# Deeper product ring and longer sum lag, with the quad half-sums split between GpSimd adds and accumulating DMAs, and the hot one-hot buffer moved into x_quad

A Trainium2 kernel in raw Bass, reviewed for correctness before it was run.

## The reference

~~~python
import numpy as np
import jax
import jax.numpy as jnp
def _softmax(x, axis=-1):
    return jax.nn.softmax(x, axis=axis)
def _gelu(x):
    return jax.nn.gelu(x, approximate=True)
def _silu(x):
    return jax.nn.silu(x)
def _sigmoid(x):
    return jax.nn.sigmoid(x)
def _layernorm(x, axis=-1, eps=1e-05):
    m = jnp.mean(x, axis=axis, keepdims=True)
    v = jnp.var(x, axis=axis, keepdims=True)
    return (x - m) / jnp.sqrt(v + eps)
def _scatter_add(tgt, idx, src, axis=0):
    return tgt.at[idx].add(src)
def _segment_sum(src, seg, n):
    return jax.ops.segment_sum(src, seg, n)
kernel_name = 'mk_dlrm_tower_d1_rec_r8_2623c5'
def setup_inputs(seed: int=0):
    np.random.seed(seed)
    _w = jnp.asarray
    def _rec_inputs():
        import jax
        import jax.numpy as jnp
        _tk = jax.random.key(seed)
        dense_ctx = jax.random.normal(jax.random.fold_in(_tk, 190), (512, 16), jnp.float32)
        ids = jnp.stack([jax.random.randint(jax.random.fold_in(_tk, 200 + f), (512,), 0, v, jnp.int32) for f, v in enumerate([125000, 12500, 1000, 1000, 1000, 125000, 1250, 12500, 1250, 12500, 12500, 125000, 1000, 12500, 1250, 12500, 1250, 1000, 1250, 1250, 1250, 1250, 1250, 1250, 1000, 1250, 12500, 1000, 1000, 1000, 1250, 1250, 1000, 1000, 1000, 1000, 1000, 1000, 1250, 1250])], axis=1)
        tbl_0 = 0.05 * jax.random.normal(jax.random.fold_in(_tk, 500 + 0), (125000, 64), jnp.float32)
        tbl_1 = 0.05 * jax.random.normal(jax.random.fold_in(_tk, 500 + 1), (12500, 64), jnp.float32)
        tbl_2 = 0.05 * jax.random.normal(jax.random.fold_in(_tk, 500 + 2), (1000, 64), jnp.float32)
        tbl_3 = 0.05 * jax.random.normal(jax.random.fold_in(_tk, 500 + 3), (1000, 64), jnp.float32)
        tbl_4 = 0.05 * jax.random.normal(jax.random.fold_in(_tk, 500 + 4), (1000, 64), jnp.float32)
        tbl_5 = 0.05 * jax.random.normal(jax.random.fold_in(_tk, 500 + 5), (125000, 64), jnp.float32)
        tbl_6 = 0.05 * jax.random.normal(jax.random.fold_in(_tk, 500 + 6), (1250, 64), jnp.float32)
        tbl_7 = 0.05 * jax.random.normal(jax.random.fold_in(_tk, 500 + 7), (12500, 64), jnp.float32)
        tbl_8 = 0.05 * jax.random.normal(jax.random.fold_in(_tk, 500 + 8), (1250, 64), jnp.float32)
        tbl_9 = 0.05 * jax.random.normal(jax.random.fold_in(_tk, 500 + 9), (12500, 64), jnp.float32)
        tbl_10 = 0.05 * jax.random.normal(jax.random.fold_in(_tk, 500 + 10), (12500, 64), jnp.float32)
        tbl_11 = 0.05 * jax.random.normal(jax.random.fold_in(_tk, 500 + 11), (125000, 64), jnp.float32)
        tbl_12 = 0.05 * jax.random.normal(jax.random.fold_in(_tk, 500 + 12), (1000, 64), jnp.float32)
        tbl_13 = 0.05 * jax.random.normal(jax.random.fold_in(_tk, 500 + 13), (12500, 64), jnp.float32)
        tbl_14 = 0.05 * jax.random.normal(jax.random.fold_in(_tk, 500 + 14), (1250, 64), jnp.float32)
        tbl_15 = 0.05 * jax.random.normal(jax.random.fold_in(_tk, 500 + 15), (12500, 64), jnp.float32)
        tbl_16 = 0.05 * jax.random.normal(jax.random.fold_in(_tk, 500 + 16), (1250, 64), jnp.float32)
        tbl_17 = 0.05 * jax.random.normal(jax.random.fold_in(_tk, 500 + 17), (1000, 64), jnp.float32)
        tbl_18 = 0.05 * jax.random.normal(jax.random.fold_in(_tk, 500 + 18), (1250, 64), jnp.float32)
        tbl_19 = 0.05 * jax.random.normal(jax.random.fold_in(_tk, 500 + 19), (1250, 64), jnp.float32)
        tbl_20 = 0.05 * jax.random.normal(jax.random.fold_in(_tk, 500 + 20), (1250, 64), jnp.float32)
        tbl_21 = 0.05 * jax.random.normal(jax.random.fold_in(_tk, 500 + 21), (1250, 64), jnp.float32)
        tbl_22 = 0.05 * jax.random.normal(jax.random.fold_in(_tk, 500 + 22), (1250, 64), jnp.float32)
        tbl_23 = 0.05 * jax.random.normal(jax.random.fold_in(_tk, 500 + 23), (1250, 64), jnp.float32)
        tbl_24 = 0.05 * jax.random.normal(jax.random.fold_in(_tk, 500 + 24), (1000, 64), jnp.float32)
        tbl_25 = 0.05 * jax.random.normal(jax.random.fold_in(_tk, 500 + 25), (1250, 64), jnp.float32)
        tbl_26 = 0.05 * jax.random.normal(jax.random.fold_in(_tk, 500 + 26), (12500, 64), jnp.float32)
        tbl_27 = 0.05 * jax.random.normal(jax.random.fold_in(_tk, 500 + 27), (1000, 64), jnp.float32)
        tbl_28 = 0.05 * jax.random.normal(jax.random.fold_in(_tk, 500 + 28), (1000, 64), jnp.float32)
        tbl_29 = 0.05 * jax.random.normal(jax.random.fold_in(_tk, 500 + 29), (1000, 64), jnp.float32)
        tbl_30 = 0.05 * jax.random.normal(jax.random.fold_in(_tk, 500 + 30), (1250, 64), jnp.float32)
        tbl_31 = 0.05 * jax.random.normal(jax.random.fold_in(_tk, 500 + 31), (1250, 64), jnp.float32)
        tbl_32 = 0.05 * jax.random.normal(jax.random.fold_in(_tk, 500 + 32), (1000, 64), jnp.float32)
        tbl_33 = 0.05 * jax.random.normal(jax.random.fold_in(_tk, 500 + 33), (1000, 64), jnp.float32)
        tbl_34 = 0.05 * jax.random.normal(jax.random.fold_in(_tk, 500 + 34), (1000, 64), jnp.float32)
        tbl_35 = 0.05 * jax.random.normal(jax.random.fold_in(_tk, 500 + 35), (1000, 64), jnp.float32)
        tbl_36 = 0.05 * jax.random.normal(jax.random.fold_in(_tk, 500 + 36), (1000, 64), jnp.float32)
        tbl_37 = 0.05 * jax.random.normal(jax.random.fold_in(_tk, 500 + 37), (1000, 64), jnp.float32)
        tbl_38 = 0.05 * jax.random.normal(jax.random.fold_in(_tk, 500 + 38), (1250, 64), jnp.float32)
        tbl_39 = 0.05 * jax.random.normal(jax.random.fold_in(_tk, 500 + 39), (1250, 64), jnp.float32)
        _rk = jax.random.fold_in(_tk, 7)
        W_top1 = 0.0354441 * jax.random.normal(jax.random.fold_in(_tk, 801), (796, 512), jnp.float32)
        W_top2 = 0.0441942 * jax.random.normal(jax.random.fold_in(_tk, 802), (512, 256), jnp.float32)
        W_top3 = 0.0625 * jax.random.normal(jax.random.fold_in(_tk, 803), (256, 1), jnp.float32)
        b_top1 = jnp.zeros((512,), jnp.float32)
        b_top2 = jnp.zeros((256,), jnp.float32)
        return (dense_ctx, ids, tbl_0, tbl_1, tbl_2, tbl_3, tbl_4, tbl_5, tbl_6, tbl_7, tbl_8, tbl_9, tbl_10, tbl_11, tbl_12, tbl_13, tbl_14, tbl_15, tbl_16, tbl_17, tbl_18, tbl_19, tbl_20, tbl_21, tbl_22, tbl_23, tbl_24, tbl_25, tbl_26, tbl_27, tbl_28, tbl_29, tbl_30, tbl_31, tbl_32, tbl_33, tbl_34, tbl_35, tbl_36, tbl_37, tbl_38, tbl_39, W_top1, b_top1, W_top2, b_top2, W_top3)
    dense_ctx, ids, tbl_0, tbl_1, tbl_2, tbl_3, tbl_4, tbl_5, tbl_6, tbl_7, tbl_8, tbl_9, tbl_10, tbl_11, tbl_12, tbl_13, tbl_14, tbl_15, tbl_16, tbl_17, tbl_18, tbl_19, tbl_20, tbl_21, tbl_22, tbl_23, tbl_24, tbl_25, tbl_26, tbl_27, tbl_28, tbl_29, tbl_30, tbl_31, tbl_32, tbl_33, tbl_34, tbl_35, tbl_36, tbl_37, tbl_38, tbl_39, W_top1, b_top1, W_top2, b_top2, W_top3 = _rec_inputs()
    def _L0_rec_setup():
        import jax, jax.numpy as jnp
        import numpy as np
        def _pair_indices(num_fields):
            i_idx, j_idx = np.triu_indices(num_fields, k=1)
            return (jnp.asarray(i_idx), jnp.asarray(j_idx))
        key = jax.random.key(seed)
        k1, k2 = jax.random.split(key)
        B, F, D = (256, 40, 64)
        P = F * (F - 1) // 2
        x = jax.random.normal(k1, (B, F, D), dtype=jnp.float32)
        W = jax.random.normal(k2, (P, D, D), dtype=jnp.float32) * (1.0 / np.sqrt(D))
        return {'x': x, 'W': W}
    _L0_rec_all = _L0_rec_setup()
    _L0_rec_in = {k: v for k, v in _L0_rec_all.items() if k in ('W',)}
    del _L0_rec_all
    return {'dense_ctx': dense_ctx, 'ids': ids, 'tbl_0': tbl_0, 'tbl_1': tbl_1, 'tbl_2': tbl_2, 'tbl_3': tbl_3, 'tbl_4': tbl_4, 'tbl_5': tbl_5, 'tbl_6': tbl_6, 'tbl_7': tbl_7, 'tbl_8': tbl_8, 'tbl_9': tbl_9, 'tbl_10': tbl_10, 'tbl_11': tbl_11, 'tbl_12': tbl_12, 'tbl_13': tbl_13, 'tbl_14': tbl_14, 'tbl_15': tbl_15, 'tbl_16': tbl_16, 'tbl_17': tbl_17, 'tbl_18': tbl_18, 'tbl_19': tbl_19, 'tbl_20': tbl_20, 'tbl_21': tbl_21, 'tbl_22': tbl_22, 'tbl_23': tbl_23, 'tbl_24': tbl_24, 'tbl_25': tbl_25, 'tbl_26': tbl_26, 'tbl_27': tbl_27, 'tbl_28': tbl_28, 'tbl_29': tbl_29, 'tbl_30': tbl_30, 'tbl_31': tbl_31, 'tbl_32': tbl_32, 'tbl_33': tbl_33, 'tbl_34': tbl_34, 'tbl_35': tbl_35, 'tbl_36': tbl_36, 'tbl_37': tbl_37, 'tbl_38': tbl_38, 'tbl_39': tbl_39, 'W_top1': W_top1, 'b_top1': b_top1, 'W_top2': W_top2, 'b_top2': b_top2, 'W_top3': W_top3, 'L0_rec_W': _L0_rec_in['W']}
def reference(dense_ctx, ids, tbl_0, tbl_1, tbl_2, tbl_3, tbl_4, tbl_5, tbl_6, tbl_7, tbl_8, tbl_9, tbl_10, tbl_11, tbl_12, tbl_13, tbl_14, tbl_15, tbl_16, tbl_17, tbl_18, tbl_19, tbl_20, tbl_21, tbl_22, tbl_23, tbl_24, tbl_25, tbl_26, tbl_27, tbl_28, tbl_29, tbl_30, tbl_31, tbl_32, tbl_33, tbl_34, tbl_35, tbl_36, tbl_37, tbl_38, tbl_39, W_top1, b_top1, W_top2, b_top2, W_top3, L0_rec_W):
    import jax
    import jax.numpy as jnp
    def _L0_rec_ref(x, W):
        import jax, jax.numpy as jnp
        import numpy as np
        def _pair_indices(num_fields):
            i_idx, j_idx = np.triu_indices(num_fields, k=1)
            return (jnp.asarray(i_idx), jnp.asarray(j_idx))
        B, F, D = x.shape
        i_idx, j_idx = _pair_indices(F)
        vi = x[:, i_idx, :]
        vj = x[:, j_idx, :]
        viW = jnp.einsum('bpd,pde->bpe', vi, W)
        out = jnp.einsum('bpe,bpe->bp', viW, vj)
        return out
    e = jnp.stack([tbl_0[ids[:, 0]], tbl_1[ids[:, 1]], tbl_2[ids[:, 2]], tbl_3[ids[:, 3]], tbl_4[ids[:, 4]], tbl_5[ids[:, 5]], tbl_6[ids[:, 6]], tbl_7[ids[:, 7]], tbl_8[ids[:, 8]], tbl_9[ids[:, 9]], tbl_10[ids[:, 10]], tbl_11[ids[:, 11]], tbl_12[ids[:, 12]], tbl_13[ids[:, 13]], tbl_14[ids[:, 14]], tbl_15[ids[:, 15]], tbl_16[ids[:, 16]], tbl_17[ids[:, 17]], tbl_18[ids[:, 18]], tbl_19[ids[:, 19]], tbl_20[ids[:, 20]], tbl_21[ids[:, 21]], tbl_22[ids[:, 22]], tbl_23[ids[:, 23]], tbl_24[ids[:, 24]], tbl_25[ids[:, 25]], tbl_26[ids[:, 26]], tbl_27[ids[:, 27]], tbl_28[ids[:, 28]], tbl_29[ids[:, 29]], tbl_30[ids[:, 30]], tbl_31[ids[:, 31]], tbl_32[ids[:, 32]], tbl_33[ids[:, 33]], tbl_34[ids[:, 34]], tbl_35[ids[:, 35]], tbl_36[ids[:, 36]], tbl_37[ids[:, 37]], tbl_38[ids[:, 38]], tbl_39[ids[:, 39]]], axis=1)
    z = _L0_rec_ref(e, L0_rec_W)
    z = z.reshape(z.shape[0], -1)
    h = jnp.concatenate([z, dense_ctx], axis=1)
    h = jnp.maximum(h @ W_top1 + b_top1, 0.0)
    h = jnp.maximum(h @ W_top2 + b_top2, 0.0)
    y = h @ W_top3
    return y
_drawn_inputs = setup_inputs
def setup_inputs(seed=0):
    import zlib
    import numpy as np
    out = dict(_drawn_inputs(seed))
    spreads = {'b_top1': (0.0, 0.1), 'b_top2': (0.0, 0.1)}
    factors = {}
    for name, (base, spread) in spreads.items():
        noise = np.random.default_rng([zlib.crc32(name.encode()), seed]).standard_normal(out[name].shape)
        drawn = base * np.exp(spread * noise) if base else spread * noise
        out[name] = jnp.asarray(drawn.astype(out[name].dtype))
    for name, factor in factors.items():
        out[name] = (out[name] * factor).astype(out[name].dtype)
    return out
~~~

## The kernel before

This version passed the check below.

~~~python
from contextlib import ExitStack
import concourse.bass as bass
from concourse import mybir
F32 = mybir.dt.float32
I32 = mybir.dt.int32
ALU = mybir.AluOpType
ACT = mybir.ActivationFunctionType
ROWS = 128
BANK = 512
FIELDS = 40
DIM = 64
BATCH = 512
DENSE = 16
CHUNKS = BATCH // ROWS
UNITS = FIELDS // 2
QUAD = 32
ROUND = 4
DUO_SLOTS = 3
PROD_ROUNDS = 4
PROD_SLOTS = PROD_ROUNDS * ROUND
LAG = 2
GATHER_SLOTS = 4
W_SLOTS = 8
PAIRED = 12
QUADS = (UNITS - PAIRED) // 2
BLOCK_ROUNDS = QUAD // 4
DENSE_AT = 104
GATHERS_A_ROUND = 2
def pair_index(i, j):
    return i * FIELDS - i * (i + 1) // 2 + (j - i - 1)
HOT_FIELDS = [2, 3, 4, 12]
HOT_UNITS = len(HOT_FIELDS) // 2
LANES = 125
HOT_SLOTS = 3
FIELD_ORDER = HOT_FIELDS + [f for f in range(FIELDS) if f not in HOT_FIELDS]
def fields_of(u):
    return FIELD_ORDER[2 * u], FIELD_ORDER[2 * u + 1]
class Plan:
    def __init__(self):
        pairs = []
        for u in range(PAIRED):
            pairs += [("pair", k, u) for k in range(u)]
            if u % 2:
                pairs.append(("own", u - 1, u))
        assert len(pairs) % ROUND == 0
        self.rounds = [pairs[i:i + ROUND] for i in range(0, len(pairs), ROUND)]
        self.quad_start = []
        inside = []
        for c in range(QUADS):
            u = PAIRED + 2 * c
            self.quad_start.append(len(self.rounds))
            inside += [("pair", u, u + 1), ("own", u, u + 1)]
            if len(inside) == ROUND:
                self.rounds.append(inside)
                inside = []
            for k in range(0, u, 2):
                self.rounds.append([("low", k, c), ("low", k + 1, c), ("high", k, c), ("high", k + 1, c)])
        assert not inside
        self.duos = [d for r in self.rounds for d in r]
        self.blocks = -(-len(self.rounds) // BLOCK_ROUNDS)
        self.tail_rows = 4 * (len(self.rounds) - BLOCK_ROUNDS * (self.blocks - 1))
        self.first_shared = self.quad_start[1] - 2
        self.added = [r for r in range(self.first_shared, len(self.rounds), 2) if self.is_quad(r)]
    def is_quad(self, r):
        return self.rounds[r][0][0] == "low"
    def first_round(self, u):
        if u >= PAIRED:
            return self.quad_start[(u - PAIRED) // 2]
        return next(d for d, duo in enumerate(self.duos) if u in duo[1:]) // ROUND
    def transposed_at(self, u):
        if u >= PAIRED:
            return ROUND * (self.first_round(u) - 2 + u % 2)
        return next(d for d, duo in enumerate(self.duos) if u in duo[1:])
    def tile_pairs(self, d, half):
        kind, k, c = self.duos[d]
        if kind == "own":
            a, b = fields_of(c if half else k)
            return ((b, a, slice(0, DIM)), None) if half else (None, (a, b, slice(0, DIM)))
        i = fields_of(k)[half]
        if kind == "pair":
            return tuple((i, j, slice(0, DIM)) for j in fields_of(c))
        part = slice(0, DIM // 2) if kind == "low" else slice(DIM // 2, DIM)
        u = PAIRED + 2 * c
        return tuple((i, j, part) for j in fields_of(u) + fields_of(u + 1))
    def place(self, d, half):
        r, n = divmod(d, ROUND)
        row = 4 * (r % BLOCK_ROUNDS)
        if not self.is_quad(r):
            row += 2 * (n // 2)
        return r // BLOCK_ROUNDS, 2 * (n % 2) + half, row
def dlrm_tower(nc, ids, hot_ids, lane_rows, tables, w1_in, w2_in, head_in, dense_in, w_in, identity, selector, out):
    plan = Plan()
    NBLK = plan.blocks
    H1 = w1_in.shape[2]
    H2 = w2_in.shape[2]
    M1, M2 = H1 // ROWS, H2 // ROWS
    TAIL_K = DENSE_AT + DENSE
    with ExitStack() as ctx:
        def sb(name, shape, dt=F32):
            return ctx.enter_context(nc.sbuf_tensor(name, shape, dt))
        def psum(name, shape):
            return ctx.enter_context(nc.psum_tensor(name, shape, F32))
        def sem(name):
            return ctx.enter_context(nc.semaphore(name))
        ids_sb = sb("ids_sb", [ROWS, CHUNKS, FIELDS], I32)
        ident = sb("ident", [ROWS, ROWS])
        select = sb("select", [ROWS, 2, 2 * QUAD])
        per_lane = lane_rows.shape[1]
        hot_ids_sb = sb("hot_ids_sb", [LANES, HOT_UNITS, 2, BATCH], I32)
        lane_rows_sb = sb("lane_rows_sb", [LANES, per_lane])
        hot_tables = sb("hot_tables", [LANES, HOT_UNITS, 2, per_lane * DIM])
        hot = sb("hot", [LANES, HOT_SLOTS, 2, BATCH])
        gathered = sb("gathered", [ROWS, GATHER_SLOTS, CHUNKS, 2 * DIM])
        x = sb("x", [ROWS, UNITS, BATCH])
        x_quad = sb("x_quad", [ROWS, 2 * QUADS, BATCH])
        w = sb("w", [ROWS, W_SLOTS, ROUND, ROWS])
        prod = sb("prod", [ROWS, PROD_SLOTS, 2, BATCH])
        zT = sb("zT", [ROWS, NBLK, BATCH])
        w1 = sb("w1", [ROWS, NBLK, H1])
        w2 = sb("w2", [ROWS, M1, H2])
        head = sb("head", [ROWS, M1 + 2 * M2])
        y_row = sb("y_row", [1, BATCH])
        h1 = [prod[:, m // 2, m % 2, :] for m in range(M1)]
        h2 = [prod[:, M1 // 2 + m // 2, m % 2, :] for m in range(M2)]
        b1, b2, w3 = head[:, 0:M1], head[:, M1:M1 + M2], head[:, M1 + M2:M1 + 2 * M2]
        y_ps = psum("y_ps", [ROWS, DUO_SLOTS, 2, BANK])
        z_ps = psum("z_ps", [ROWS, BANK])
        t_ps = psum("t_ps", [ROWS, BANK])
        h1_ps = [t_ps[:, :], y_ps[:, 0, 0, :], y_ps[:, 0, 1, :], y_ps[:, 1, 0, :]]
        h2_ps = [y_ps[:, 1, 1, :], y_ps[:, 2, 0, :]]
        out_ps = y_ps[0:1, 2, 1, :]
        assert M1 == len(h1_ps) and M2 == len(h2_ps)
        ids_loaded = sem("ids_loaded")
        ident_loaded = sem("ident_loaded")
        select_loaded = sem("select_loaded")
        head_loaded = sem("head_loaded")
        w1_loaded = sem("w1_loaded")
        dense_loaded = sem("dense_loaded")
        lane_rows_loaded = sem("lane_rows_loaded")
        hot_ids_loaded = [sem(f"hot_ids_loaded{u}") for u in range(HOT_UNITS)]
        hot_tables_loaded = [sem(f"hot_tables_loaded{u}") for u in range(HOT_UNITS)]
        hot_ready = sem("hot_ready")
        hot_used = sem("hot_used")
        w_loaded = [sem(f"w_loaded{s}") for s in range(W_SLOTS)]
        unit_gathered = [sem(f"unit_gathered{s}") for s in range(GATHER_SLOTS)]
        unit_transposed = sem("unit_transposed")
        x_ready = sem("x_ready")
        quad_ready = sem("quad_ready")
        y_ready = sem("y_ready")
        prod_ready = sem("prod_ready")
        added = [sem(f"added{s}") for s in range(2)]
        summed = sem("summed")
        z_saved = sem("z_saved")
        tail_saved = sem("tail_saved")
        h1_summed = sem("h1_summed")
        h1_ready = sem("h1_ready")
        h2_summed = sem("h2_summed")
        h2_ready = sem("h2_ready")
        out_summed = sem("out_summed")
        out_ready = sem("out_ready")
        out_stored = sem("out_stored")
        block = ctx.enter_context(nc.Block())
        @block.sync
        def _(sp):
            sp.dma_start(ids_sb[:, :, :], ids).then_inc(ids_loaded, 16)
            for u in range(HOT_UNITS):
                sp.dma_start(hot_ids_sb[:, u, :, :],
                             hot_ids[u:u + 1, :, :].broadcast_to([LANES, 2, BATCH])).then_inc(hot_ids_loaded[u], 16)
            sp.dma_start(ident[:, :], identity).then_inc(ident_loaded, 16)
            for r in range(len(plan.rounds)):
                slot = r % W_SLOTS
                if r == 2:
                    sp.wait_ge(x_ready, 1)
                if r >= W_SLOTS:
                    sp.wait_ge(y_ready, ROUND * (r - W_SLOTS + 1))
                sp.dma_start(w[:, slot, :, :], w_in[:, ROUND * r:ROUND * (r + 1), :]).then_inc(w_loaded[slot], 16)
            sp.wait_ge(out_ready, 1)
            sp.dma_start(out.rearrange("b o -> o b"), y_row[:, :]).then_inc(out_stored, 16)
            sp.wait_ge(out_stored, 16)
        @block.gpsimd
        def _(pool):
            pool.wait_ge(ids_loaded, 16)
            def gather(g):
                u, part = divmod(g, 2 * CHUNKS)
                s, c = divmod(part, CHUNKS)
                f = fields_of(u)[s]
                slot = u % GATHER_SLOTS
                if part == 0 and u >= HOT_UNITS + GATHER_SLOTS:
                    pool.wait_ge(unit_transposed, u - HOT_UNITS - GATHER_SLOTS + 1)
                nc.gpsimd.indirect_dma_start(
                    gathered[:, slot, c, s * DIM:(s + 1) * DIM], None, tables[f][:, :],
                    bass.IndirectOffsetOnAxis(ap=ids_sb[:, c, f:f + 1], axis=0),
                ).then_inc(unit_gathered[slot], 16)
            gathers = 2 * CHUNKS * UNITS
            g = 2 * CHUNKS * HOT_UNITS
            while g < 2 * CHUNKS * (PAIRED + 4):
                gather(g)
                g += 1
            for r in range(plan.first_shared, len(plan.rounds)):
                for _ in range(GATHERS_A_ROUND):
                    if g < gathers:
                        gather(g)
                        g += 1
                if r in plan.added:
                    for n in range(2):
                        low = (ROUND * r + n) % PROD_SLOTS
                        high = low + 2
                        pool.wait_ge(prod_ready, ROUND * r + n + 3)
                        pool.dma_start(prod[:, low, :, :], prod[:, high, :, :],
                                       accum_op=ALU.add).then_inc(added[plan.added.index(r) % 2], 16)
        @block.scalar
        def _(act):
            act.dma_start(lane_rows_sb[:, :], lane_rows).then_inc(lane_rows_loaded, 16)
            for u in range(HOT_UNITS):
                for s, f in enumerate(fields_of(u)):
                    act.dma_start(hot_tables[:, u, s, :],
                                  tables[f].rearrange("(p q) e -> p (q e)", q=per_lane)).then_inc(
                                      hot_tables_loaded[u], 16)
            act.dma_start(select[:, :, :], selector).then_inc(select_loaded, 16)
            act.dma_start(head[:, :], head_in).then_inc(head_loaded, 16)
            act.dma_start(zT[DENSE_AT:TAIL_K, NBLK - 1, :], dense_in).then_inc(dense_loaded, 16)
            def save_x(u):
                if u < HOT_UNITS:
                    act.wait_ge(hot_used, per_lane * (u + 1))
                else:
                    act.wait_ge(unit_transposed, u - HOT_UNITS + 1)
                nc.scalar.copy(x[:, u, :], t_ps[:, :]).then_inc(x_ready, 1)
                if u >= PAIRED:
                    act.wait_ge(x_ready, u + 1)
                    for s in range(2):
                        for h in range(2):
                            n = 2 * (u % 2) + s
                            last = nc.scalar.copy(x_quad[n * QUAD:(n + 1) * QUAD, u - PAIRED - u % 2 + h, :],
                                                  x[s * DIM + h * QUAD:s * DIM + (h + 1) * QUAD, u, :])
                    last.then_inc(quad_ready, 1)
            def save_z(b):
                act.wait_ge(summed, BLOCK_ROUNDS * (b + 1))
                nc.scalar.copy(zT[:, b, :], z_ps[:, :]).then_inc(z_saved, 1)
            for r in range(len(plan.rounds)):
                for d in range(ROUND * r, ROUND * (r + 1)):
                    for u in range(UNITS):
                        if plan.transposed_at(u) == d:
                            save_x(u)
                if r == 12:
                    act.dma_start(w1[:, :, :], w1_in).then_inc(w1_loaded, 16)
                    act.dma_start(w2[:, :, :], w2_in).then_inc(w1_loaded, 16)
                if (r - LAG) % BLOCK_ROUNDS == BLOCK_ROUNDS - 1 and r >= LAG:
                    save_z((r - LAG) // BLOCK_ROUNDS)
            act.wait_ge(summed, len(plan.rounds))
            nc.scalar.copy(zT[0:3 * QUAD, NBLK - 1, :], z_ps[0:3 * QUAD, :]).then_inc(z_saved, 1)
            act.wait_ge(head_loaded, 16)
            for m in range(M1):
                act.wait_ge(h1_summed, m + 1)
                nc.scalar.activation(h1[m], h1_ps[m], ACT.Relu, bias=b1[:, m:m + 1]).then_inc(h1_ready, 1)
            for m in range(M2):
                act.wait_ge(h2_summed, m + 1)
                nc.scalar.activation(h2[m], h2_ps[m], ACT.Relu, bias=b2[:, m:m + 1]).then_inc(h2_ready, 1)
            act.wait_ge(out_summed, 1)
            nc.scalar.copy(y_row[:, :], out_ps).then_inc(out_ready, 1)
        @block.vector
        def _(dve):
            dve.wait_ge(lane_rows_loaded, 16)
            for u in range(HOT_UNITS):
                dve.wait_ge(hot_ids_loaded[u], 16)
                for q in range(per_lane):
                    n = per_lane * u + q
                    if n >= HOT_SLOTS:
                        dve.wait_ge(hot_used, n - HOT_SLOTS + 1)
                    nc.vector.tensor_scalar(hot[:, n % HOT_SLOTS, :, :], hot_ids_sb[:, u, :, :],
                                            lane_rows_sb[:, q:q + 1], None, ALU.is_equal).then_inc(hot_ready, 1)
            have = {"x": 0, "quads": 0}
            for d, (kind, k, c) in enumerate(plan.duos):
                r = d // ROUND
                if kind in ("low", "high"):
                    if c >= have["quads"]:
                        have["quads"] = c + 1
                        dve.wait_ge(quad_ready, 2 * have["quads"])
                    n = 2 * c if kind == "low" else 2 * c + 1
                    factor = x_quad[:, n:n + 1, :].broadcast_to([ROWS, 2, BATCH])
                else:
                    if c >= have["x"]:
                        have["x"] = c + 1
                        dve.wait_ge(x_ready, have["x"])
                    if kind == "own":
                        factor = x[:, k:k + 2, :]
                    else:
                        factor = x[:, c:c + 1, :].broadcast_to([ROWS, 2, BATCH])
                dve.wait_ge(y_ready, d + 1)
                if d % ROUND == 0 and r >= PROD_ROUNDS:
                    dve.wait_ge(summed, r - PROD_ROUNDS + 1)
                nc.vector.tensor_tensor(prod[:, d % PROD_SLOTS, :, :], y_ps[:, d % DUO_SLOTS, :, :], factor,
                                        ALU.mult).then_inc(prod_ready, 1)
            dve.wait_ge(summed, len(plan.rounds))
            nc.vector.tensor_copy(zT[3 * QUAD:3 * QUAD + plan.tail_rows, NBLK - 1, :],
                                  z_ps[3 * QUAD:3 * QUAD + plan.tail_rows, :]).then_inc(tail_saved, 1)
        @block.tensor
        def _(pe):
            def pick_unit(u):
                pe.wait_ge(hot_tables_loaded[u], 32)
                if u:
                    pe.wait_ge(x_ready, u)
                for q in range(per_lane):
                    n = per_lane * u + q
                    pe.wait_ge(hot_ready, n + 1)
                    for s in range(2):
                        last = nc.tensor.matmul(t_ps[s * DIM:(s + 1) * DIM, :],
                                                hot_tables[:, u, s, q * DIM:(q + 1) * DIM],
                                                hot[:, n % HOT_SLOTS, s, :], start=q == 0, stop=q == per_lane - 1)
                    last.then_inc(hot_used, 1)
            def transpose_unit(u):
                turn = (u - HOT_UNITS) // GATHER_SLOTS + 1
                pe.wait_ge(unit_gathered[u % GATHER_SLOTS], 16 * 2 * CHUNKS * turn)
                pe.wait_ge(x_ready, u)
                for c in range(CHUNKS):
                    last = nc.tensor.transpose(t_ps[:, c * ROWS:(c + 1) * ROWS],
                                               gathered[:, u % GATHER_SLOTS, c, :], ident[:, :])
                last.then_inc(unit_transposed, 1)
            have = {"x": 0}
            def interact(d):
                kind, k, c = plan.duos[d]
                r = d // ROUND
                if d % ROUND == 0:
                    pe.wait_ge(w_loaded[r % W_SLOTS], 16 * (r // W_SLOTS + 1))
                need = (c if kind == "own" else k) + 1
                if need > have["x"]:
                    pe.wait_ge(x_ready, need)
                    have["x"] = need
                if d >= DUO_SLOTS:
                    pe.wait_ge(prod_ready, d - DUO_SLOTS + 1)
                for half in range(2):
                    rows = slice(half * DIM, half * DIM + DIM)
                    u = k + half if kind == "own" else k
                    last = nc.tensor.matmul(y_ps[:, d % DUO_SLOTS, half, :], w[rows, r % W_SLOTS, d % ROUND, :],
                                            x[rows, u, :], start=True, stop=True)
                last.then_inc(y_ready, 1)
            def sum_round(r):
                b, _, row = plan.place(ROUND * r, 0)
                quad = plan.is_quad(r)
                if row == 0 and b:
                    pe.wait_ge(z_saved, b)
                closes = row == QUAD - 4 or r == len(plan.rounds) - 1
                if r in plan.added:
                    turn, slot = divmod(plan.added.index(r), 2)
                    pe.wait_ge(added[slot], 32 * (turn + 1))
                    duos = range(ROUND * r, ROUND * r + 2)
                else:
                    pe.wait_ge(prod_ready, ROUND * (r + 1))
                    duos = range(ROUND * r, ROUND * (r + 1))
                for d in duos:
                    for half in range(2):
                        _, q, row = plan.place(d, half)
                        last = nc.tensor.matmul(z_ps[q * QUAD:(q + 1) * QUAD, :],
                                                select[:, 1 if quad else 0, QUAD - row:2 * QUAD - row],
                                                prod[:, d % PROD_SLOTS, half, :],
                                                start=(r % BLOCK_ROUNDS == 0 and d < ROUND * r + 2),
                                                stop=closes and d >= duos[-1] - 1)
                last.then_inc(summed, 1)
            def layer1(m, blocks):
                for b in blocks:
                    rows = slice(0, TAIL_K if b == NBLK - 1 else ROWS)
                    last = nc.tensor.matmul(h1_ps[m], w1[rows, b, m * ROWS:(m + 1) * ROWS], zT[rows, b, :],
                                            start=(b == 0), stop=(b == NBLK - 1))
                return last
            pe.wait_ge(ident_loaded, 16)
            for r in range(len(plan.rounds)):
                for d in range(ROUND * r, ROUND * (r + 1)):
                    for u in range(UNITS):
                        if plan.transposed_at(u) == d:
                            if u < HOT_UNITS:
                                pick_unit(u)
                            else:
                                transpose_unit(u)
                    interact(d)
                if r == LAG:
                    pe.wait_ge(select_loaded, 16)
                if r >= LAG:
                    sum_round(r - LAG)
            sum_round(len(plan.rounds) - LAG)
            pe.wait_ge(w1_loaded, 32)
            pe.wait_ge(z_saved, NBLK - 1)
            layer1(0, range(NBLK - 1))
            for r in range(len(plan.rounds) - LAG + 1, len(plan.rounds)):
                sum_round(r)
            for m in range(1, M1):
                layer1(m, range(NBLK - 1))
            pe.wait_ge(dense_loaded, 16)
            pe.wait_ge(z_saved, NBLK)
            pe.wait_ge(tail_saved, 1)
            for m in range(M1):
                layer1(m, [NBLK - 1]).then_inc(h1_summed, 1)
            for m in range(M2):
                for k in range(M1):
                    if m == 0:
                        pe.wait_ge(h1_ready, k + 1)
                    last = nc.tensor.matmul(h2_ps[m], w2[:, k, m * ROWS:(m + 1) * ROWS], h1[k],
                                            start=(k == 0), stop=(k == M1 - 1))
                last.then_inc(h2_summed, 1)
            pe.wait_ge(head_loaded, 16)
            for k in range(M2):
                pe.wait_ge(h2_ready, k + 1)
                last = nc.tensor.matmul(out_ps, w3[:, k:k + 1], h2[k], start=(k == 0), stop=(k == M2 - 1))
            last.then_inc(out_summed, 1)
def kernel(**inputs):
    import numpy as np
    import concourse.bacc as bacc
    from concourse.bass_utils import run_bass_kernel_spmd
    plan = Plan()
    identity = np.eye(ROWS, dtype=np.float32)
    selector = np.zeros((ROWS, 2, 2 * QUAD), np.float32)
    for e in range(ROWS):
        selector[e, 0, QUAD + e // DIM] = 1.0
        selector[e, 1, QUAD + e // QUAD] = 1.0
    W = np.asarray(inputs["L0_rec_W"])
    w_rows = np.zeros((ROWS, len(plan.duos), ROWS), np.float32)
    W_top1 = np.asarray(inputs["W_top1"])
    w1_rows = np.zeros((ROWS, plan.blocks, W_top1.shape[1]), np.float32)
    for d in range(len(plan.duos)):
        for half in range(2):
            b, q, row = plan.place(d, half)
            for side, pair in enumerate(plan.tile_pairs(d, half)):
                if pair is None:
                    continue
                i, j, part = pair
                p = pair_index(min(i, j), max(i, j))
                n = part.stop - part.start
                w_rows[half * DIM:(half + 1) * DIM, d, side * n:(side + 1) * n] = (W[p] if i < j else W[p].T)[:, part]
                w1_rows[q * QUAD + row + side, b] = W_top1[p]
    pairs = FIELDS * (FIELDS - 1) // 2
    w1_rows[DENSE_AT:DENSE_AT + DENSE, plan.blocks - 1] = W_top1[pairs:]
    def by_rows(a):
        a = np.asarray(a)
        return a.reshape(-1, ROWS, a.shape[-1] if a.ndim > 1 else 1).transpose(1, 0, 2)
    w2_rows = by_rows(inputs["W_top2"])
    head = np.concatenate([by_rows(inputs[n])[:, :, 0] for n in ("b_top1", "b_top2", "W_top3")], axis=1)
    nc = bacc.Bacc("TRN2", target_bir_lowering=False, num_devices=1)
    arrays = {}
    def given(name, array):
        array = np.ascontiguousarray(array)
        arrays[name] = array
        return nc.dram_tensor(name, array.shape, mybir.dt.from_np(array.dtype), kind="ExternalInput").ap()
    hot_rows = inputs[f"tbl_{HOT_FIELDS[0]}"].shape[0]
    lane_rows = np.arange(hot_rows, dtype=np.float32).reshape(LANES, -1)
    hot_ids = np.asarray(inputs["ids"])[:, HOT_FIELDS].T.reshape(HOT_UNITS, 2, BATCH)
    tables = [given(f"in_tbl_{f}", inputs[f"tbl_{f}"]) for f in range(FIELDS)]
    ids = given("ids_rows", np.asarray(inputs["ids"]).reshape(CHUNKS, ROWS, FIELDS).transpose(1, 0, 2))
    out = nc.dram_tensor("out_0", (BATCH, 1), F32, kind="ExternalOutput").ap()
    dlrm_tower(nc, ids, given("hot_ids", hot_ids), given("lane_rows", lane_rows), tables, given("w1_rows", w1_rows), given("w2_rows", w2_rows), given("head_rows", head),
               given("dense_rows", np.asarray(inputs["dense_ctx"]).T), given("w_rows", w_rows),
               given("identity", identity), given("selector", selector), out)
    r = run_bass_kernel_spmd(nc, [arrays], core_ids=[0])
    return r.results[0]["out_0"]
~~~

## The change

The product ring grows from four rounds to five and the selector sums trail the interactions by three rounds, so that more low/high half-sums can be done off the TensorE. While embedding gathers are still being issued, two rounds in three are summed by accumulating DMAs; after that, rounds alternate between a GpSimd `tensor_tensor` and a DMA. Space for the larger ring comes from placing the one-hot buffer `hot` in the later columns of `x_quad` and cutting the weight ring to six slots. The wait for the identity moves to the first transpose, so the hot-unit matmuls can start sooner.

~~~diff
--- before.py
+++ after.py
@@ -15,13 +15,13 @@
 UNITS = FIELDS // 2
 QUAD = 32
 ROUND = 4
 DUO_SLOTS = 3
-PROD_ROUNDS = 4
+PROD_ROUNDS = 5
 PROD_SLOTS = PROD_ROUNDS * ROUND
-LAG = 2
+LAG = 3
 GATHER_SLOTS = 4
-W_SLOTS = 8
+W_SLOTS = 6
 PAIRED = 12
 QUADS = (UNITS - PAIRED) // 2
 BLOCK_ROUNDS = QUAD // 4
 DENSE_AT = 104
@@ -59,9 +59,21 @@
         self.duos = [d for r in self.rounds for d in r]
         self.blocks = -(-len(self.rounds) // BLOCK_ROUNDS)
         self.tail_rows = 4 * (len(self.rounds) - BLOCK_ROUNDS * (self.blocks - 1))
         self.first_shared = self.quad_start[1] - 2
-        self.added = [r for r in range(self.first_shared, len(self.rounds), 2) if self.is_quad(r)]
+        self.added_by_pool = []
+        self.added_by_dma = []
+        shared = CHUNKS * 2 * (UNITS - PAIRED - 4) // GATHERS_A_ROUND
+        for r in range(self.first_shared, len(self.rounds) - 2):
+            if not self.is_quad(r):
+                continue
+            if r < self.first_shared + shared:
+                if r % 3:
+                    self.added_by_dma.append(r)
+            elif r % 2:
+                self.added_by_dma.append(r)
+            else:
+                self.added_by_pool.append(r)
     def is_quad(self, r):
         return self.rounds[r][0][0] == "low"
     def first_round(self, u):
         if u >= PAIRED:
@@ -108,12 +120,12 @@
         per_lane = lane_rows.shape[1]
         hot_ids_sb = sb("hot_ids_sb", [LANES, HOT_UNITS, 2, BATCH], I32)
         lane_rows_sb = sb("lane_rows_sb", [LANES, per_lane])
         hot_tables = sb("hot_tables", [LANES, HOT_UNITS, 2, per_lane * DIM])
-        hot = sb("hot", [LANES, HOT_SLOTS, 2, BATCH])
         gathered = sb("gathered", [ROWS, GATHER_SLOTS, CHUNKS, 2 * DIM])
         x = sb("x", [ROWS, UNITS, BATCH])
         x_quad = sb("x_quad", [ROWS, 2 * QUADS, BATCH])
+        hot = x_quad[0:LANES, 2 * (QUADS - HOT_SLOTS):2 * QUADS, :]
         w = sb("w", [ROWS, W_SLOTS, ROUND, ROWS])
         prod = sb("prod", [ROWS, PROD_SLOTS, 2, BATCH])
         zT = sb("zT", [ROWS, NBLK, BATCH])
         w1 = sb("w1", [ROWS, NBLK, H1])
@@ -147,9 +159,10 @@
         x_ready = sem("x_ready")
         quad_ready = sem("quad_ready")
         y_ready = sem("y_ready")
         prod_ready = sem("prod_ready")
-        added = [sem(f"added{s}") for s in range(2)]
+        added = sem("added")
+        dma_added = [sem(f"dma_added{s}") for s in range(PROD_ROUNDS)]
         summed = sem("summed")
         z_saved = sem("z_saved")
         tail_saved = sem("tail_saved")
         h1_summed = sem("h1_summed")
@@ -200,15 +213,18 @@
                 for _ in range(GATHERS_A_ROUND):
                     if g < gathers:
                         gather(g)
                         g += 1
-                if r in plan.added:
-                    for n in range(2):
-                        low = (ROUND * r + n) % PROD_SLOTS
-                        high = low + 2
+                for n in range(2):
+                    low = prod[:, (ROUND * r + n) % PROD_SLOTS, :, :]
+                    high = prod[:, (ROUND * r + n) % PROD_SLOTS + 2, :, :]
+                    if r in plan.added_by_pool:
                         pool.wait_ge(prod_ready, ROUND * r + n + 3)
-                        pool.dma_start(prod[:, low, :, :], prod[:, high, :, :],
-                                       accum_op=ALU.add).then_inc(added[plan.added.index(r) % 2], 16)
+                        nc.gpsimd.tensor_tensor(low, low, high, ALU.add).then_inc(added, 1)
+                    elif r in plan.added_by_dma:
+                        turn = plan.added_by_dma.index(r)
+                        pool.wait_ge(prod_ready, ROUND * r + n + 3)
+                        pool.dma_start(low, high, accum_op=ALU.add).then_inc(dma_added[turn % PROD_ROUNDS], 16)
         @block.scalar
         def _(act):
             act.dma_start(lane_rows_sb[:, :], lane_rows).then_inc(lane_rows_loaded, 16)
             for u in range(HOT_UNITS):
@@ -245,8 +261,10 @@
                     act.dma_start(w1[:, :, :], w1_in).then_inc(w1_loaded, 16)
                     act.dma_start(w2[:, :, :], w2_in).then_inc(w1_loaded, 16)
                 if (r - LAG) % BLOCK_ROUNDS == BLOCK_ROUNDS - 1 and r >= LAG:
                     save_z((r - LAG) // BLOCK_ROUNDS)
+            if (len(plan.rounds) - 1 - LAG) // BLOCK_ROUNDS < NBLK - 1:
+                save_z(NBLK - 2)
             act.wait_ge(summed, len(plan.rounds))
             nc.scalar.copy(zT[0:3 * QUAD, NBLK - 1, :], z_ps[0:3 * QUAD, :]).then_inc(z_saved, 1)
             act.wait_ge(head_loaded, 16)
             for m in range(M1):
@@ -265,9 +283,9 @@
                 for q in range(per_lane):
                     n = per_lane * u + q
                     if n >= HOT_SLOTS:
                         dve.wait_ge(hot_used, n - HOT_SLOTS + 1)
-                    nc.vector.tensor_scalar(hot[:, n % HOT_SLOTS, :, :], hot_ids_sb[:, u, :, :],
+                    nc.vector.tensor_scalar(hot[:, 2 * (n % HOT_SLOTS):2 * (n % HOT_SLOTS) + 2, :], hot_ids_sb[:, u, :, :],
                                             lane_rows_sb[:, q:q + 1], None, ALU.is_equal).then_inc(hot_ready, 1)
             have = {"x": 0, "quads": 0}
             for d, (kind, k, c) in enumerate(plan.duos):
                 r = d // ROUND
@@ -304,12 +322,14 @@
                     pe.wait_ge(hot_ready, n + 1)
                     for s in range(2):
                         last = nc.tensor.matmul(t_ps[s * DIM:(s + 1) * DIM, :],
                                                 hot_tables[:, u, s, q * DIM:(q + 1) * DIM],
-                                                hot[:, n % HOT_SLOTS, s, :], start=q == 0, stop=q == per_lane - 1)
+                                                hot[:, 2 * (n % HOT_SLOTS) + s, :], start=q == 0, stop=q == per_lane - 1)
                     last.then_inc(hot_used, 1)
             def transpose_unit(u):
                 turn = (u - HOT_UNITS) // GATHER_SLOTS + 1
+                if u == HOT_UNITS:
+                    pe.wait_ge(ident_loaded, 16)
                 pe.wait_ge(unit_gathered[u % GATHER_SLOTS], 16 * 2 * CHUNKS * turn)
                 pe.wait_ge(x_ready, u)
                 for c in range(CHUNKS):
                     last = nc.tensor.transpose(t_ps[:, c * ROWS:(c + 1) * ROWS],
@@ -338,11 +358,14 @@
                 quad = plan.is_quad(r)
                 if row == 0 and b:
                     pe.wait_ge(z_saved, b)
                 closes = row == QUAD - 4 or r == len(plan.rounds) - 1
-                if r in plan.added:
-                    turn, slot = divmod(plan.added.index(r), 2)
-                    pe.wait_ge(added[slot], 32 * (turn + 1))
+                if r in plan.added_by_pool:
+                    pe.wait_ge(added, 2 * (plan.added_by_pool.index(r) + 1))
+                    duos = range(ROUND * r, ROUND * r + 2)
+                elif r in plan.added_by_dma:
+                    turn, slot = divmod(plan.added_by_dma.index(r), PROD_ROUNDS)
+                    pe.wait_ge(dma_added[slot], 32 * (turn + 1))
                     duos = range(ROUND * r, ROUND * r + 2)
                 else:
                     pe.wait_ge(prod_ready, ROUND * (r + 1))
                     duos = range(ROUND * r, ROUND * (r + 1))
@@ -360,9 +383,8 @@
                     rows = slice(0, TAIL_K if b == NBLK - 1 else ROWS)
                     last = nc.tensor.matmul(h1_ps[m], w1[rows, b, m * ROWS:(m + 1) * ROWS], zT[rows, b, :],
                                             start=(b == 0), stop=(b == NBLK - 1))
                 return last
-            pe.wait_ge(ident_loaded, 16)
             for r in range(len(plan.rounds)):
                 for d in range(ROUND * r, ROUND * (r + 1)):
                     for u in range(UNITS):
                         if plan.transposed_at(u) == d:
~~~

## The check

The check is the build for the chip, then a run in the instruction-level simulator with its race detector on. The run must end, and the outputs must be finite and agree with the reference within bounds. The ways it can end:

A. it passes
B. a data race: two accesses to the same memory (SBUF, PSUM or DRAM) that nothing orders, a PSUM bank conflict among them
C. a semaphore race: a wait that different increments can meet, or an increment or clear that is not ordered with a wait and can change what the wait sees
D. deadlock or hang: instructions wait on each other for ever, whether the build finds the cycle, the simulator stops, or the run times out
E. NaN or inf turns up in an output or on the way
F. wrong values: finite, but they differ from the reference by more than the check allows
G. a read of memory that was never written or still holds another tile's data, or an access out of bounds
H. the build refuses the kernel: no space, an operand or instruction that the hardware rules do not allow, or a check of the builder such as low-precision accumulation
I. the chip stops the program with an error

## The review, before the run

**Plan in numbers.** There are 18 paired rounds, and the quad groups start at rounds 18, 24, 32 and 40. The total is 50 rounds, 200 duos and `NBLK` 7. `first_shared` is 22 and `shared` is 4·2·4//2 = 16. `added_by_dma` is 22, 23, 25, 26, 28, 29, 31, 32, 34, 35, 37, 39, 41, 43, 45, 47, and `added_by_pool` is 38, 42, 44, 46. Rounds 24 and 40 are not quads and are skipped. Rounds 48 and 49 are summed in full.

**Half-sum semaphores (least trusted place).** Each DMA round puts two increments of 16 on `dma_added[turn % PROD_ROUNDS]`, and PE waits for `32 * (turn + 1)`.
- The reuse pairs are 22→29, 23→31, 25→32, 26→34, 28→35, 29→37, 31→39, 32→41, 34→43, 35→45, 37→47, all at least 7 rounds apart.
- The later DMA waits on `prod_ready` of its round. DVE starts that round only after `dve.wait_ge(summed, r - PROD_ROUNDS + 1)`, so everything up to round r−5 is already summed. The increments cannot mix.
- `added` takes one increment per Pool add. Waits of 2, 4, 6 and 8 match.

**Product ring.** Round r uses slots 4r%20 to 4r%20+3, so `+ 2` for the high half never leaves the ring. Pool waits for `ROUND * r + n + 3`, which covers duo 4r+n+2 and the low duo before it. DVE rewrites a slot only after PE summed its former round, and that sum waited for the add. The add's read of the high half and its write of the low half are therefore both complete.

**`hot` inside `x_quad`.** The view covers columns 2–7 and 125 lanes; slot n%3 takes two columns.
- Columns 2 and 3 are first overwritten at `save_x(14)`. ACT has by then passed `act.wait_ge(hot_used, per_lane * (u + 1))` with u=1, which is 16, so all 16 one-hot writes and their matmuls are done.
- Units 12 and 13 write only columns 0 and 1.
- ACT fills all four quadrants of each column before `quad_ready`, so lanes 125–127 are not read unwritten.

**Block saves with LAG 3.** In the loop `save_z` runs at r = 10, 18, 26, 34, 42 for blocks 0–4. After it, (49−3)//8 = 5 < 6 triggers `save_z(NBLK - 2)`, which is block 5. It waits for `summed` 48, and PE reaches 48 at `sum_round(47)`, before its own wait for `z_saved` 6. The final copy makes 7, as waited. PE then sums rounds 48 and 49, and 49 waits for `prod_ready` 200 before layer 1 reuses the `y_ps` banks. `t_ps` is free because round 40's own-pair waited for `x_ready` 20.

**Deadlock.** PE's interaction in round r needs DVE's first product of round r, which needs `summed` r−4. PE has by then summed through r−4, so one round is spare. The gathers of units 16–19 sit in Pool rounds 22–25, 26–29, 30–33 and 34–37. Their transposes come at rounds 30, 31, 38 and 39. Pool's waits in between are on products of earlier rounds. The gather waits, `unit_transposed` 11 to 14, are met by PE round 23.

**Weight ring.** Six slots: SP waits for `y_ready` of round r−6, and PE waits for `16 * (r // W_SLOTS + 1)`. These agree.

**Identity.** Unit 2 is the first transpose, at duo 2, and nothing reads `ident` earlier.

**Space.** `prod` grows by 16384 bytes per partition; `hot` frees 12288 and `w` frees 4096. The total stays at 212672 bytes, the same as before.

**Engine rules.** The Pool add is fp32 with all operands in SBUF. The Trainium skill's GPSIMD page forbids that engine only PSUM here. The accumulating DMA stays on the Pool queue, and its form already passed.

**Final reuse.** `h1` and `h2` use prod slots 0–2, last used by round 45. That round is summed before `h1_summed`.

**Numerics.** The half-sums are still fp32, and start flags still open each quadrant in the first two duos of a block, which both added forms keep.

Chances: A 93%, B 2%, C 1%, D 1%, E 0.3%, F 1%, G 0.4%, H 1%, I 0.3%.

Forecast: A.

## The result

The version passed the check.

## An earlier try

An earlier version of this change deadlocked:

~~~text
DeadlockException: Deadlock detected!
simulate(): machine quiescent with 31 timeline(s) still parked — deadlock:
  core 0 I-1301: parked on SemWait { wait: SyncWait { sync_type: semaphore, id: 134, ant_name: Some("summed"), wait_mode: sem_ge_imm, wait_value: Some(50), wait_reg: None }, receive_overhead_ns: 7 }
  core 0 I-152: parked on SemWait { wait: SyncWait { sync_type: semaphore, id: 142, ant_name: Some("out_ready"), wait_mode: sem_ge_imm, wait_value: Some(1), wait_reg: None }, receive_overhead_ns: 0 }
  core 0 I-2491: parked on DeviceAcquire { device: Engine { engine: PE, component: WAIT_STAGE }, role: OTHER, parts: DeviceParts { mask: 65535, mode: 0 } }
  core 0 I-2491: parked on SemWait { wait: SyncWait { sync_type: semaphore, id: 135, ant_name: Some("z_saved"), wait_mode: sem_ge_imm, wait_value: Some(6), wait_reg: None }, receive_overhead_ns: 29 }
  core 0 I-2492: parked on DeviceAcquire { device: Engine { engine: PE, component: WAIT_STAGE }, role: OTHER, parts: DeviceParts { mask: 65535, mode: 0 } }
  core 0 I-2493: parked on DeviceAcquire { device: Engine { engine: PE, component: WAIT_STAGE }, role: OTHER, parts: DeviceParts { mask: 65535, mode: 0 } }
[cut]
~~~

From that version to this one:

~~~diff
--- before.py
+++ after.py
@@ -262,6 +262,8 @@
                     act.dma_start(w2[:, :, :], w2_in).then_inc(w1_loaded, 16)
                 if (r - LAG) % BLOCK_ROUNDS == BLOCK_ROUNDS - 1 and r >= LAG:
                     save_z((r - LAG) // BLOCK_ROUNDS)
+            if (len(plan.rounds) - 1 - LAG) // BLOCK_ROUNDS < NBLK - 1:
+                save_z(NBLK - 2)
             act.wait_ge(summed, len(plan.rounds))
             nc.scalar.copy(zT[0:3 * QUAD, NBLK - 1, :], z_ps[0:3 * QUAD, :]).then_inc(z_saved, 1)
             act.wait_ge(head_loaded, 16)
~~~

## Which parts matter

Each of these was run through the same check:

- the change without its part at lines 308 to 312 (from `hot[:, n % HOT_SLOTS, s, :], start=q == 0, stop=q == per_lane - 1)`) of the kernel before: was refused by the build ("IndexError: too many indices for AP: access pattern is 3-dimensional, but 4 were indexed /   line 467, in kernel: dlrm_tower(nc, ids, given("hot_ids", hot_ids), given("lane_rows", lane_rows), tables, given("w1_rows", w1_rows), given("w2_rows", w2_rows), given("head_rows", head), /   line 314, in dlrm_tower: @block.tensor")

## Why

**Block saves against the longer lag.** This place decided the earlier try. PE, after its main loop, runs `sum_round(len(plan.rounds) - LAG)`, then `pe.wait_ge(z_saved, NBLK - 1)`, and only later sums rounds 48 and 49. With 50 rounds and `LAG` 3, the saves inside the ACT loop fall at r = 10, 18, 26, 34 and 42, which is five saves. The sixth would fall at r = 50, which does not exist. With `LAG` 2 it fell at r = 49.

In the earlier try ACT went straight from its loop to `act.wait_ge(summed, len(plan.rounds))`. That wait stands before the next copy that increments `z_saved`. PE's wait for six saves stands before the sums that would bring `summed` from 48 to 50. So ACT waited for PE's last two sums and PE waited for ACT's sixth save. The tool message shows both: I-1301 on `summed` with value 50, and I-2491 on `z_saved` with value 6.

The only difference to the passing version is the two lines ending in `save_z(NBLK - 2)`. They need `summed` 48, which PE reaches before its wait.

The new condition does not fit every lag. With `LAG` 2 it reads 47 // 8 = 5 < 6 and would save block 5 a second time. PE's `pe.wait_ge(z_saved, NBLK)` could then pass before the final copy (not run).

**Half-sum semaphores.** Sixteen rounds use the DMA form and four use the Pool form. Each DMA round adds 32 to one of five semaphores, and rounds that share one are at least 7 apart. DVE starts round r only after `dve.wait_ge(summed, r - PROD_ROUNDS + 1)`, so rounds up to r − 5 are summed and their DMA waits have passed. A later DMA therefore cannot fill an earlier wait. With the old two semaphores, rounds 22 and 25 would share one, only 3 rounds apart, and increments of both could meet one wait (not run).

**Product slots.** Pool waits for `ROUND * r + n + 3`, which counts the high duo 4r + n + 2. PE waits for the finished half-sum before it reads the low slot, and DVE rewrites the slot only after `summed` moves on. A Pool wait one smaller would let the add read a high half still being written (not run).

**Lag against ring.** At the start of round r, PE has raised `summed` to r − 3, and DVE needs r − 4. One round is spare. A `LAG` of 5 with the same ring would make PE wait for a product that needs a sum PE has not reached (not run).

**The one-hot view.** `hot` covers columns 2 to 7 of `x_quad`. Units 12 and 13 write columns 0 and 1; the first overwrite comes with unit 14. ACT has by then passed `act.wait_ge(hot_used, per_lane * (u + 1))` for unit 1, a count of 16, so every one-hot matmul has read its operand. The view has three dimensions. The run that left the PE matmul with its old index was refused with "too many indices for AP: access pattern is 3-dimensional, but 4 were indexed".

**Space.** The listed buffers come to 212672 bytes per partition, the same as before. The Trainium skill's page on SBUF gives about 208 KiB usable, which is 212992 bytes. Keeping `hot` as its own 12288 bytes would exceed that (not run).

**Identity.** Unit 2 is the first transpose, at duo 2, and the wait now stands under `if u == HOT_UNITS:`, ahead of it.

**Not settled.** Only the block save and the matmul index were taken out in a run. The other orderings rest on the code and on one pass with the race detector on. No time is shown, so nothing tells whether the new split is faster.

## On a chip

A simulator pass leaves open whether the accumulating DMAs behave the same on a chip: the Trainium skill's page on DMA says that such a transfer reads its destination and writes it later with nothing holding the bytes between. The code guards this with the `prod_ready` wait before each transfer and the `dma_added` wait before PE reads, but no chip run is shown.

## The review in hindsight

The forecast was right, and the deciding step is under "Block saves with LAG 3". It listed the in-loop saves at r = 10, 18, 26, 34, 42 and saw that block 5 falls outside the loop. It then worked out that "(49−3)//8 = 5 < 6 triggers `save_z(NBLK - 2)`", and placed `summed` 48 before PE's wait for `z_saved` 6. The earlier try deadlocked exactly where those two lines were missing, so this count separates the two versions.

The review named the half-sum semaphores as the least trusted place. It closed that doubt properly: it listed every reuse pair, took the smallest distance of 7 rounds, and tied it to DVE's `summed` wait. The space total and the overwrite time of the `hot` columns were also counted rather than assumed. No step in it is contradicted by a run.

## What to carry to other kernels

When a lag or pipeline depth changes, list every trip on which a loop-driven event fires and check that the last one still falls inside the loop. Here one more round of lag pushed a save past the end, and two engines waited on each other until an epilogue save was added. When a buffer becomes a view of another, follow every index expression that uses it: one matmul left with its old index was enough for the build to refuse the kernel.
